# A change to a kernel

A Trainium2 kernel in Tile for eight cores. Each change is traced through the code before it is run; then its result is given, and at the end why.

## The inputs

From the reference program:

~~~python
kernel_name = 'mk_seq_postln_d1_jaxref_r8_36a04b'
_drawn_inputs = setup_float32
def setup_float32(seed: int=0):
    np.random.seed(seed)
    _w = jnp.asarray
    def _L0_attn_setup():
        import jax, jax.numpy as jnp
        import numpy as np
        B, S, D_IN = (2, 256, 128)
        D_OUT, H, WINDOW = (128, 16, 64)
        HD = D_OUT // H
        key = jax.random.key(0)
        k1, k2, k3, k4 = jax.random.split(key, 4)
        scale_in = 1.0 / np.sqrt(D_IN)
        scale_out = 1.0 / np.sqrt(D_OUT)
        return {'x': jax.random.normal(k1, (B, S, D_IN), dtype=jnp.float32), 'w_qkv': jax.random.normal(k2, (3 * D_OUT, D_IN), dtype=jnp.float32) * scale_in, 'w_out': jax.random.normal(k3, (D_OUT, D_OUT), dtype=jnp.float32) * scale_out, 'b_out': jax.random.normal(k4, (D_OUT,), dtype=jnp.float32) * scale_out}
    _L0_attn_in = _L0_attn_setup()
    def _L0_ffn_setup():
        import jax, jax.numpy as jnp
        import numpy as np
        B, S, H = (2, 128, 128)
        DFF = 256
        E = 8
        TOPK = 2
        def _expert_ffn(x, w1, b1, w2, b2, wg, bg, w3, b3):
            x1 = jnp.einsum('bsh,hf->bsf', x, w1) + b1
            x2 = jnp.einsum('bsh,hf->bsf', x, w2) + b2
            z = x1 * x2
            s = jax.nn.silu(jnp.einsum('bsf,fg->bsg', z, wg) + bg)
            return jnp.einsum('bsg,gh->bsh', s, w3) + b3
        key = jax.random.key(0)
        ks = jax.random.split(key, 12)
        sc = 0.02
        return {'x': jax.random.normal(ks[0], (B, S, H), jnp.float32), 'gate_w': jax.random.normal(ks[1], (H, E), jnp.float32) * sc, 'gate_b': jnp.zeros((E,), jnp.float32), 'w1': jax.random.normal(ks[2], (E, H, DFF), jnp.float32) * sc, 'b1': jnp.zeros((E, DFF), jnp.float32), 'w2': jax.random.normal(ks[3], (E, H, DFF), jnp.float32) * sc, 'b2': jnp.zeros((E, DFF), jnp.float32), 'wg': jax.random.normal(ks[4], (E, DFF, DFF), jnp.float32) * sc, 'bg': jnp.zeros((E, DFF), jnp.float32), 'w3': jax.random.normal(ks[5], (E, DFF, H), jnp.float32) * sc, 'b3': jnp.zeros((E, H), jnp.float32)}
    _L0_ffn_in = _L0_ffn_setup()
    _d = {'L0_attn_x': _L0_attn_in['x'], 'L0_attn_w_qkv': _L0_attn_in['w_qkv'], 'L0_attn_w_out': _L0_attn_in['w_out'], 'L0_attn_b_out': _L0_attn_in['b_out'], 'L0_ffn_gate_w': _L0_ffn_in['gate_w'], 'L0_ffn_gate_b': _L0_ffn_in['gate_b'], 'L0_ffn_w1': _L0_ffn_in['w1'], 'L0_ffn_b1': _L0_ffn_in['b1'], 'L0_ffn_w2': _L0_ffn_in['w2'], 'L0_ffn_b2': _L0_ffn_in['b2'], 'L0_ffn_wg': _L0_ffn_in['wg'], 'L0_ffn_bg': _L0_ffn_in['bg'], 'L0_ffn_w3': _L0_ffn_in['w3'], 'L0_ffn_b3': _L0_ffn_in['b3']}
    _x0 = _d['L0_attn_x']
    _d['L0_attn_x'] = jax.random.normal(jax.random.fold_in(jax.random.key(0), 1), (4, 512, 128), dtype=_x0.dtype)
    del _x0
    return _d
def setup_float32(seed=0):
    import zlib
    import numpy as np
    out = dict(_drawn_inputs(seed))
    spreads = {'L0_ffn_gate_b': (0.0, 0.1),
     'L0_ffn_b1': (0.0, 0.8),
     'L0_ffn_b2': (0.0, 0.8),
     'L0_ffn_bg': (0.0, 0.7),
     'L0_ffn_b3': (0.0, 0.8)}
    factors = {'L0_ffn_w1': 8.0, 'L0_ffn_w2': 8.0, 'L0_ffn_wg': 8.0, 'L0_ffn_w3': 4.668}
    for name, (base, spread) in spreads.items():
        noise = np.random.default_rng([zlib.crc32(name.encode()), seed]).standard_normal(out[name].shape)
        drawn = base * np.exp(spread * noise) if base else spread * noise
        out[name] = jnp.asarray(drawn.astype(out[name].dtype))
    for name, factor in factors.items():
        out[name] = (out[name] * factor).astype(out[name].dtype)
    return out
def setup_inputs():
    return {k: jnp.asarray(v).astype(jnp.bfloat16) for k, v in setup_float32(0).items()}
~~~

## The kernel

This version passes the check below.

~~~python
import numpy as np
import ml_dtypes
from concourse import bass, mybir
BF = mybir.dt.bfloat16
F32 = mybir.dt.float32
ACT = mybir.ActivationFunctionType
ALU = mybir.AluOpType
ET = mybir.EngineType
AX = mybir.AxisListType
NEG = -1.0e30
E = 8
def input_shard_spec():
    return {"L0_attn_x": (("core_a", "core_b"), None, None)}
def _constants():
    p = np.arange(128)
    ident = np.eye(128, dtype=np.float32)
    onehot = (p[:, None] % 32 == p[None, :] % 32).astype(np.float32)
    headsel = ((p[:, None] // 8) % 4 == np.arange(4)[None, :]).astype(np.float32)
    negsel = -((p[:, None] % 32) == np.arange(8)[None, :]).astype(np.float32)
    q = (p % 32)[:, None]
    j = np.arange(128)[None, :]
    gen_t = [np.where((j > 32 * qq + q) & (j <= 32 * qq + q + 64), 0.0, NEG) for qq in range(2)]
    common = np.concatenate([ident, onehot, headsel, negsel] + gen_t, axis=1)
    by_parity = []
    for par in range(2):
        cols = []
        k = np.arange(96)[None, :]
        for b in range(4):
            ok = (k > q) & (k <= q + 64)
            if par == 0:
                ok = ok & (32 * b - 64 + k >= 0)
            cols.append(np.where(ok, 0.0, NEG))
        for qq in range(2):
            ok = (j > 32 * qq + q) & (j <= 32 * qq + q + 64)
            if par == 0:
                ok = ok & (j >= 64)
            cols.append(np.where(ok, 0.0, NEG))
        by_parity.append(np.concatenate(cols, axis=1))
    return common.astype(ml_dtypes.bfloat16), np.stack(by_parity).astype(ml_dtypes.bfloat16)
def kernel(tc, ins, outs):
    nc = tc.nc
    out = outs[0]
    x = ins["L0_attn_x"]
    common_np, parity_np = _constants()
    common_d = nc.inline_tensor(common_np, name="attn_common")
    parity_d = nc.inline_tensor(parity_np, name="attn_parity")
    pid = nc.sync.partition_id()
    par = nc.sync.snap(pid & 1)
    with tc.sbuf_pool(name="sb", bufs=1) as sb, tc.sbuf_pool(name="wk", bufs=3) as wk, \
            tc.psum_pool(name="pa", bufs=4) as pa, tc.psum_pool(name="pb", bufs=4) as pb, \
            tc.manual_schedule(engines={ET.PE, ET.Activation, ET.DVE, ET.Pool}):
        def bank_a(dtype=F32, n=512):
            return pa.tile([128, n], dtype, name="psa", tag="psa")
        def bank_b(dtype=F32, n=512):
            return pb.tile([128, n], dtype, name="psb", tag="psb")
        def hi(ap):
            n = ap.shape[-1]
            return ap.bitcast(BF)[:, 1:2 * n:2]
        x_sb = sb.tile([128, 2, 128], BF, name="x_sb")
        halo = sb.tile([64, 128], BF, name="halo")
        cst = sb.tile([128, common_np.shape[1]], BF, name="cst")
        pcst = sb.tile([128, 640], BF, name="pcst")
        wqkv = sb.tile([128, 3, 128], BF, name="wqkv")
        wout = sb.tile([128, 128], BF, name="wout")
        bout = sb.tile([1, 128], BF, name="bout")
        brow = sb.tile([32, 128], BF, name="brow")
        bgrow = sb.tile([8, 256], BF, name="bgrow")
        gw = sb.tile([128, 8], BF, name="gw")
        gb = sb.tile([1, 8], BF, name="gb")
        b3 = sb.tile([8, 128], BF, name="b3")
        w1 = sb.tile([128, E, 256], BF, name="w1")
        w2 = sb.tile([128, E, 256], BF, name="w2")
        wg = sb.tile([128, E, 2, 256], BF, name="wg")
        w3 = sb.tile([128, E, 2, 128], BF, name="w3")
        nc.scalar.dma_start(out=wqkv[:], in_=ins["L0_attn_w_qkv"][:, :].rearrange("(t p) i -> p t i", p=128))
        nc.scalar.dma_start(out=cst[:], in_=common_d[:, :])
        nc.sync.dma_start(out=x_sb[:], in_=x[0, bass.ds(par * 256, 256), :].rearrange("(p c) f -> p c f", c=2))
        nc.sync.dma_start(out=halo[:], in_=x[0, 192:256, :])
        nc.sync.dma_start(out=pcst[:], in_=parity_d[bass.ds(par, 1), :, :].rearrange("o p f -> p (o f)"))
        nc.sync.dma_start(out=wout[:], in_=ins["L0_attn_w_out"][:, :])
        nc.sync.dma_start(out=bout[:], in_=ins["L0_attn_b_out"][:].unsqueeze(0))
        nc.sync.dma_start(out=brow[0:16, :], in_=ins["L0_ffn_b1"][:, :].rearrange("e (c p) -> (e c) p", c=2))
        nc.sync.dma_start(out=brow[16:32, :], in_=ins["L0_ffn_b2"][:, :].rearrange("e (c p) -> (e c) p", c=2))
        nc.sync.dma_start(out=bgrow[:], in_=ins["L0_ffn_bg"][:, :])
        nc.sync.dma_start(out=gw[:], in_=ins["L0_ffn_gate_w"][:, :])
        nc.sync.dma_start(out=gb[:], in_=ins["L0_ffn_gate_b"][:].unsqueeze(0))
        nc.sync.dma_start(out=b3[:], in_=ins["L0_ffn_b3"][:, :])
        for h in range(2):
            s = slice(4 * h, 4 * h + 4)
            nc.sync.dma_start(out=w1[:, s, :], in_=ins["L0_ffn_w1"][s, :, :].rearrange("e h f -> h e f"))
            nc.sync.dma_start(out=w2[:, s, :], in_=ins["L0_ffn_w2"][s, :, :].rearrange("e h f -> h e f"))
            nc.sync.dma_start(out=wg[:, s, :, :], in_=ins["L0_ffn_wg"][s, :, :].rearrange("e (k p) g -> p e k g", k=2))
            nc.sync.dma_start(out=w3[:, s, :, :], in_=ins["L0_ffn_w3"][s, :, :].rearrange("e (p k) h -> p e k h", k=2))
        ident = cst[:, 0:128]
        onehot = cst[:, 128:256]
        headsel = cst[:, 256:260]
        negsel = cst[:, 260:268]
        mask_t = cst[:, 268:524]
        mask_s0 = pcst[:, 0:384]
        mask_t0 = pcst[:, 384:640]
        ones = sb.tile([1, 128], BF, name="ones")
        nhalf = sb.tile([128, 2], F32, name="nhalf")
        m = sb.tile([128, 2, 2, 128], BF, name="m")
        zero = sb.tile([128, 512], BF, name="zero")
        identf = sb.tile([128, 128], F32, name="identf")
        gwf = sb.tile([128, 8], F32, name="gwf")
        Kh = sb.tile([128, 320], BF, name="Kh")
        nident = sb.tile([128, 128], BF, name="nident")
        Kl = sb.tile([128, 320], BF, name="Kl")
        Q32 = sb.tile([128, 8, 4, 32], F32, name="Q32")
        Ql = sb.tile([128, 8, 4, 32], BF, name="Ql")
        V32 = sb.tile([128, 4, 4, 33], F32, name="V32")
        Vl = sb.tile([128, 4, 4, 32], BF, name="Vl")
        Qh = hi(Q32[:].rearrange("p a b c -> p (a b c)")).rearrange("p (a b c) -> p a b c", a=8, b=4)
        Vh = hi(V32[:].rearrange("p a b c -> p (a b c)")).rearrange("p (a b c) -> p a b c", a=4, b=4)
        nc.vector.memset(zero[:], 0.0)
        nc.gpsimd.memset(m[:].rearrange("p a b c -> p (a b c)"), 0.0)
        nc.gpsimd.memset(V32[:, :, :, 32:33], 1.0)
        nc.gpsimd.memset(ones[:], 1.0)
        nc.gpsimd.memset(nhalf[:], -0.5)
        warm = sb.tile([128, 1], F32, name="warm")
        nc.scalar.activation(out=warm[:], in_=nhalf[:, 0:1], func=ACT.Exp)
        d_ps = bank_b()
        for _ in range(6):
            nc.tensor.matmul(d_ps[:], lhsT=zero[:, 0:128], rhs=zero[:], start=True, stop=True)
        nc.vector.tensor_scalar(out=nident[:], in0=ident, scalar1=-1.0, scalar2=None, op0=ALU.mult)
        wT = sb.tile([128, 3, 128], BF, name="wT")
        woT = sb.tile([128, 128], BF, name="woT")
        woP = sb.tile([128, 128], BF, name="woP")
        xT = sb.tile([128, 320], BF, name="xT")
        t_ps = bank_a(BF, 384)
        for t in range(3):
            nc.tensor.transpose(t_ps[:, t * 128:(t + 1) * 128], wqkv[:, t, :], ident)
        nc.scalar.copy(wT[:].rearrange("p a b -> p (a b)"), t_ps[:])
        x_ps = bank_a(BF, 320)
        for c in range(2):
            nc.tensor.transpose(x_ps[:, 64 + c * 128:64 + (c + 1) * 128], x_sb[:, c, :], ident)
        nc.tensor.transpose(x_ps[:, 0:64], halo[:], ident[0:64, 0:64])
        nc.vector.tensor_copy(xT[:, 64:320].rearrange("h (p c) -> h c p", c=2),
                              x_ps[:, 64:320].rearrange("h (c p) -> h c p", c=2))
        nc.scalar.copy(xT[:, 0:64], x_ps[:, 0:64])
        for _ in range(6):
            nc.tensor.matmul(d_ps[:, 0:128], lhsT=zero[:, 0:128], rhs=zero[:, 0:128], start=True, stop=True)
        rg = [slice(32 * g, 32 * g + 32) for g in range(4)]
        flat = lambda ap: ap.rearrange("p a b c -> p (a b c)")
        q_ps = bank_b()
        nc.tensor.matmul(q_ps[:, 0:256], lhsT=wT[:, 0, :], rhs=xT[:, 64:320], start=True, stop=True)
        k_ps = bank_b()
        nc.tensor.matmul(k_ps[:, 0:320], lhsT=wT[:, 1, :], rhs=xT[:], start=True, stop=True)
        nc.scalar.copy(Kh[:], k_ps[:, 0:320])
        nc.tensor.matmul(d_ps[:, 0:320], lhsT=wT[:, 1, :], rhs=xT[:], start=True, stop=False)
        def expand_q(H):
            b4 = slice(4 * H, 4 * H + 4)
            nc.vector.tensor_tensor(
                out=Q32[:, b4, :, :],
                in0=q_ps[:, 128 * H:128 * H + 128].rearrange("p (b q) -> p b q", b=4).unsqueeze(2).broadcast_to([128, 4, 4, 32]),
                in1=headsel.unsqueeze(1).unsqueeze(3).broadcast_to([128, 4, 4, 32]),
                op=ALU.mult)
            nc.gpsimd.tensor_tensor(out=flat(Ql[:, b4, :, :]), in0=flat(Q32[:, b4, :, :]), in1=flat(Qh[:, b4, :, :]),
                                    op=ALU.subtract)
        SP, ST, PV = {}, {}, {}
        def scores_mask(H, gs):
            for g in gs:
                SP[H, g] = bank_a()
            for g in gs:
                r = rg[g]
                mk = mask_s0[r, :] if H == 0 else mask_s0[r, 192:288].unsqueeze(1).broadcast_to([32, 4, 96])
                nc.tensor.matmul(SP[H, g][:, 0:384], lhsT=onehot[r, :], rhs=mk, start=True, stop=False)
        def scores(H, gs):
            for b in range(4):
                blk = 4 * H + b
                for g in gs:
                    r = rg[g]
                    nc.tensor.matmul(SP[H, g][:, 96 * b:96 * b + 96], lhsT=flat(Qh[r, blk:blk + 1, :, :]),
                                     rhs=Kh[r, 32 * blk:32 * blk + 96], start=False, stop=(b == 3))
        def rowmax(H, g):
            nc.vector.tensor_reduce(out=m[:, H, g // 2 if H == 0 else 0, 32 * g:32 * g + 4],
                                    in_=SP[H, g][:, 0:384].rearrange("p (b k) -> p b k", b=4),
                                    axis=AX.X, op=ALU.max)
        mT = sb.tile([128, 2, 128], BF, name="mT")
        def max_t(H, pr, where, at):
            m_ps = where[:, at:at + 64].bitcast(BF)
            nc.tensor.transpose(m_ps, m[:, H, pr, :], ident)
            rows = slice(64 * pr, 64 * pr + 64) if H == 0 else slice(0, 128)
            nc.scalar.copy(mT[rows, H, :], m_ps[rows, :])
        P32 = sb.tile([128, 2, 4, 512], F32, name="P32")
        Pl = sb.tile([128, 2, 4, 512], BF, name="Pl")
        def scores_t(H, gs, kk, qq_, first=False):
            if first:
                for g in gs:
                    ST[H, g] = bank_b() if H == 0 or g < 2 else bank_a()
            for b in range(2):
                B = 2 * H + b
                kw = slice(64 * B, 64 * B + 128)
                for g in gs:
                    r = rg[g]
                    nc.tensor.matmul(ST[H, g][:, 256 * b:256 * b + 256], lhsT=kk[r, kw],
                                     rhs=flat(qq_[r, 2 * B:2 * B + 2, :, :]), start=(b == 0 and first), stop=False)
        def mask_scores_t(H, gs):
            for b in range(2):
                mt = mask_t0 if 2 * H + b == 0 else mask_t
                for qq in range(2):
                    for g in gs:
                        r = rg[g]
                        nc.tensor.matmul(ST[H, g][:, 256 * b + 128 * qq:256 * b + 128 * qq + 128],
                                         lhsT=mt[r, 128 * qq:128 * qq + 128], rhs=onehot[r, :], start=False, stop=False)
        def sub_max(H, gs):
            for b in range(2):
                for qq in range(2):
                    for g in gs:
                        r = rg[g]
                        nc.tensor.matmul(ST[H, g][:, 256 * b + 128 * qq:256 * b + 128 * qq + 128],
                                         lhsT=negsel[r, 2 * b + qq:2 * b + qq + 1].broadcast_to([32, 128]), rhs=mT[r, H, :],
                                         start=False, stop=(b == 1 and qq == 1))
        def exps(H, g):
            nc.scalar.activation(out=P32[:, H, g, :], in_=ST[H, g][:], func=ACT.Exp, scale=float(1.0 / np.sqrt(8.0)))
        def plo(H, g, eng):
            eng.tensor_tensor(out=Pl[:, H, g, :], in0=P32[:, H, g, :], in1=hi(P32[:, H, g, :]), op=ALU.subtract)
        Cc = sb.tile([128, 8, 4, 8], F32, name="Cc")
        rd = sb.tile([128, 4, 8], F32, name="rd")
        ctxT = sb.tile([128, 256], F32, name="ctxT")
        ctxl = sb.tile([128, 256], BF, name="ctxl")
        ctxh = hi(ctxT[:])
        def pv_hi(H, gs):
            for g in gs:
                for b in range(2):
                    B = 2 * H + b
                    if g == 0:
                        PV[H, b] = bank_b() if H == 0 else bank_a()
                    for qq in range(2):
                        k = qq * 4 + g
                        ph = hi(P32[:, H, g, :])[:, 256 * b + 128 * qq:256 * b + 128 * qq + 128]
                        nc.tensor.matmul(PV[H, b][:, 33 * k:33 * k + 33], lhsT=ph, rhs=Vh[:, B, g, :], start=(k == 0), stop=False)
                        nc.tensor.matmul(PV[H, b][:, 33 * k:33 * k + 32], lhsT=ph, rhs=Vl[:, B, g, :], start=False, stop=False)
        def pv_lo(H, gs):
            for g in gs:
                for b in range(2):
                    for qq in range(2):
                        k = qq * 4 + g
                        nc.tensor.matmul(PV[H, b][:, 33 * k:33 * k + 33],
                                         lhsT=Pl[:, H, g, 256 * b + 128 * qq:256 * b + 128 * qq + 128],
                                         rhs=Vh[:, 2 * H + b, g, :], start=False, stop=(g == 3 and qq == 1))
        def ctx(H, by_act):
            pvv = [PV[H, b][:, 0:264].rearrange("p (k d) -> p k d", k=8) for b in range(2)]
            for b in range(2):
                B = 2 * H + b
                for h in range(by_act):
                    nc.scalar.copy(Cc[rg[h], 2 * B:2 * B + 2, :, :].rearrange("p a g d -> p (a g) d"),
                                   pvv[b][rg[h], :, 8 * h:8 * h + 8])
                nc.vector.reciprocal(rd[:, B, :].unsqueeze(2), pvv[b][:, :, 32:33])
                for h in range(by_act, 4):
                    r = rg[h]
                    nc.vector.tensor_tensor(
                        out=Cc[r, 2 * B:2 * B + 2, :, :].rearrange("p a g d -> p (a g) d"),
                        in0=pvv[b][r, :, 8 * h:8 * h + 8], in1=rd[r, B, :].unsqueeze(2).broadcast_to([32, 8, 8]), op=ALU.mult)
            if by_act:
                n = 32 * by_act
                cc_ = Cc[0:n, 4 * H:4 * H + 4, :, :].rearrange("p a g d -> p (a g) d")
                rr = rd[0:n, 2 * H:2 * H + 2, :].rearrange("p a k -> p (a k)").unsqueeze(2).broadcast_to([n, 16, 8])
                nc.vector.tensor_tensor(out=cc_, in0=cc_, in1=rr, op=ALU.mult)
            half = slice(128 * H, 128 * H + 128)
            nc.vector.transpose(ctxT[:, half], Cc[:, 4 * H:4 * H + 4, :, :].rearrange("p a g d -> p (a g d)"))
            nc.vector.tensor_tensor(out=ctxl[:, half], in0=ctxT[:, half], in1=ctxh[:, half], op=ALU.subtract)
        ALL, LO, HI = range(4), range(0, 2), range(2, 4)
        scores_mask(0, ALL)
        expand_q(0)
        v_ps = bank_b()
        for B in range(4):
            nc.tensor.matmul(v_ps[:, B * 128:(B + 1) * 128], lhsT=xT[:, 64 * B:64 * B + 128], rhs=wT[:, 2, :],
                             start=True, stop=True)
        nc.tensor.matmul(d_ps[:, 0:320], lhsT=nident[:], rhs=Kh[:], start=False, stop=True)
        nc.scalar.copy(Kl[:], d_ps[:, 0:320])
        nc.scalar.copy(V32[:, :, :, 0:32], v_ps[:].rearrange("p (b g d) -> p b g d", b=4, g=4))
        scores(0, ALL)
        expand_q(1)
        nc.gpsimd.tensor_tensor(out=Vl[:], in0=V32[:, :, :, 0:32], in1=Vh[:, :, :, 0:32], op=ALU.subtract)
        scores_t(0, ALL, Kh, Qh, first=True)
        mask_scores_t(0, ALL)
        scores_t(0, ALL, Kl, Qh)
        rowmax(0, 0)
        rowmax(0, 1)
        max_t(0, 0, SP[0, 1], 448)
        scores_mask(1, LO)
        scores(1, LO)
        scores_t(0, ALL, Kh, Ql)
        sub_max(0, LO)
        rowmax(0, 2)
        rowmax(0, 3)
        max_t(0, 1, SP[0, 3], 448)
        exps(0, 0)
        scores_mask(1, HI)
        scores(1, HI)
        sub_max(0, HI)
        rowmax(1, 0)
        rowmax(1, 1)
        rowmax(1, 2)
        rowmax(1, 3)
        exps(0, 1)
        plo(0, 0, nc.gpsimd)
        exps(0, 2)
        exps(0, 3)
        scores_t(1, ALL, Kh, Qh, first=True)
        mask_scores_t(1, ALL)
        scores_t(1, ALL, Kl, Qh)
        scores_t(1, ALL, Kh, Ql)
        max_t(1, 0, SP[1, 3], 448)
        sub_max(1, ALL)
        for g in ALL:
            exps(1, g)
        plo(0, 1, nc.gpsimd)
        plo(0, 2, nc.vector)
        plo(0, 3, nc.vector)
        pv_hi(0, ALL)
        pv_lo(0, ALL)
        plo(1, 0, nc.vector)
        plo(1, 1, nc.gpsimd)
        plo(1, 2, nc.vector)
        plo(1, 3, nc.vector)
        pv_hi(1, ALL)
        ctx(0, 4)
        bias = sb.tile([128, 48], F32, name="bias")
        wo_ps = bank_b(BF, 176)
        nc.gpsimd.tensor_copy(woP[:].rearrange("p (h g d) -> p h g d", h=4, g=4),
                              wout[:].rearrange("p (g h d) -> p h g d", h=4, g=4))
        nc.gpsimd.tensor_copy(identf[:], ident)
        nc.gpsimd.tensor_copy(gwf[:], gw[:])
        nc.tensor.transpose(wo_ps[:, 0:128], woP[:], ident)
        nc.tensor.transpose(wo_ps[:, 128:160], brow[:], ident[0:32, 0:32])
        for c in range(2):
            nc.tensor.transpose(wo_ps[:, 160 + 8 * c:168 + 8 * c], bgrow[:, c:256:2], ident[0:8, 0:8])
        nc.scalar.copy(woT[:], wo_ps[:, 0:128])
        nc.scalar.copy(bias[:], wo_ps[:, 128:176])
        pv_lo(1, ALL)
        ctx(1, 2)
        warm2 = sb.tile([128, 1], F32, name="warm2")
        nc.scalar.activation(out=warm2[:], in_=nhalf[:, 0:1], func=ACT.Silu)
        def layernorm(src, dst):
            st = wk.tile([128, 2, 6], F32, name="st")
            mv = wk.tile([128, 2, 2], F32, name="mv")
            rs = wk.tile([128, 2], F32, name="rs")
            ve = wk.tile([128, 2], F32, name="ve")
            for c in range(2):
                nc.vector.bn_stats(st[:, c, :], src[:, c, :])
            for c in range(2):
                nc.vector.bn_aggr(mv[:, c, :], st[:, c, :])
            nc.vector.tensor_scalar(out=ve[:], in0=mv[:, :, 1], scalar1=1e-5, scalar2=None, op0=ALU.add)
            nc.gpsimd.tensor_tensor(out=rs[:], in0=ve[:], in1=nhalf[:], op=ALU.pow)
            for c in range(2):
                nc.vector.tensor_scalar(out=dst[:, c, :], in0=src[:, c, :], scalar1=mv[:, c, 0:1],
                                        scalar2=rs[:, c:c + 1], op0=ALU.subtract, op1=ALU.mult)
        r_ps = bank_b()
        for c in range(2):
            o = r_ps[:, 128 * c:128 * c + 128]
            nc.tensor.matmul(o, lhsT=xT[:, 64 + c:320:2], rhs=ident, start=(c == 0), stop=False)
            nc.tensor.matmul(o, lhsT=ones[:], rhs=bout[:], start=False, stop=False)
        for c in range(2):
            o = r_ps[:, 128 * c:128 * c + 128]
            nc.tensor.matmul(o, lhsT=ctxh[:, c:256:2], rhs=woT[:], start=False, stop=False)
        for c in range(2):
            o = r_ps[:, 128 * c:128 * c + 128]
            nc.tensor.matmul(o, lhsT=ctxl[:, c:256:2], rhs=woT[:], start=False, stop=(c == 1))
        x1 = sb.tile([128, 2, 128], F32, name="x1")
        layernorm(r_ps[:, 0:256].rearrange("p (c f) -> p c f", c=2), x1)
        x1T = sb.tile([128, 256], BF, name="x1T")
        x1Tf = sb.tile([128, 256], F32, name="x1Tf")
        x1_ps = bank_b()
        for c in range(2):
            nc.tensor.transpose(x1_ps[:, 128 * c:128 * c + 128], x1[:, c, :], identf[:])
        nc.vector.tensor_copy(x1T[:], x1_ps[:, 0:256])
        nc.scalar.copy(x1Tf[:], x1_ps[:, 0:256])
        we = sb.tile([128, 2, 8], F32, name="we")
        acc = sb.tile([128, 2, 128], F32, name="acc")
        P1, P2, A1, Z, HP, S, Y = {}, {}, {}, {}, {}, {}, {}
        def up(e):
            P1[e], P2[e] = bank_a(), bank_a()
            for f in range(2):
                nc.tensor.matmul(P1[e][:, 256 * f:256 * f + 256], lhsT=w1[:, e, 128 * f:128 * f + 128], rhs=x1T[:], start=True, stop=True)
                nc.tensor.matmul(P2[e][:, 256 * f:256 * f + 256], lhsT=w2[:, e, 128 * f:128 * f + 128], rhs=x1T[:], start=True, stop=True)
        def up_bias(e):
            A1[e] = wk.tile([128, 2, 256], BF, name="a1")
            for f in range(2):
                nc.scalar.activation(out=A1[e][:, f, :], in_=P1[e][:, 256 * f:256 * f + 256], func=ACT.Identity,
                                     bias=bias[:, 2 * e + f:2 * e + f + 1])
        def prod(e):
            Z[e] = wk.tile([128, 2, 256], BF, name="z")
            for f in range(2):
                nc.vector.scalar_tensor_tensor(out=Z[e][:, f, :], in0=P2[e][:, 256 * f:256 * f + 256],
                                               scalar=bias[:, 16 + 2 * e + f:16 + 2 * e + f + 1], in1=A1[e][:, f, :],
                                               op0=ALU.add, op1=ALU.mult)
        def mid(e):
            HP[e] = bank_b()
            for gc in range(2):
                for k in range(2):
                    nc.tensor.matmul(HP[e][:, 256 * gc:256 * gc + 256], lhsT=wg[:, e, k, gc:256:2], rhs=Z[e][:, k, :],
                                     start=(k == 0), stop=(k == 1))
        def silu(e):
            S[e] = wk.tile([128, 2, 256], BF, name="s")
            for gc in range(2):
                nc.scalar.activation(out=S[e][:, gc, :], in_=HP[e][:, 256 * gc:256 * gc + 256], func=ACT.Silu,
                                     bias=bias[:, 32 + 8 * gc + e:33 + 8 * gc + e])
        def down(e):
            Y[e] = bank_b()
            for c in range(2):
                for gc in range(2):
                    nc.tensor.matmul(Y[e][:, 128 * c:128 * c + 128], lhsT=S[e][:, gc, 128 * c:128 * c + 128], rhs=w3[:, e, gc, :],
                                     start=(gc == 0), stop=(gc == 1))
        def combine(e):
            for c in range(2):
                nc.vector.scalar_tensor_tensor(out=acc[:, c, :], in0=Y[e][:, 128 * c:128 * c + 128],
                                               scalar=we[:, c, e:e + 1], in1=acc[:, c, :], op0=ALU.mult, op1=ALU.add)
        up(0)
        up_bias(0)
        prod(0)
        g_ps = bank_b()
        for c in range(2):
            nc.tensor.matmul(g_ps[:, 8 * c:8 * c + 8], lhsT=x1Tf[:, 128 * c:128 * c + 128], rhs=gwf[:], start=True, stop=False)
            nc.tensor.matmul(g_ps[:, 8 * c:8 * c + 8], lhsT=ones[:], rhs=gb[:], start=False, stop=True)
        up(1)
        up_bias(1)
        lg = sb.tile([128, 2, 8], F32, name="lg")
        nc.vector.tensor_copy(lg[:].rearrange("p c e -> p (c e)"), g_ps[:, 0:16])
        mx = sb.tile([128, 2, 8], F32, name="mx")
        for c in range(2):
            nc.vector.max(out=mx[:, c, :], in_=lg[:, c, :])
        df = sb.tile([128, 2], F32, name="df")
        nc.vector.tensor_tensor(out=df[:], in0=mx[:, :, 0], in1=mx[:, :, 1], op=ALU.subtract)
        th = sb.tile([128, 2], F32, name="th")
        nc.scalar.activation(out=th[:], in_=df[:], func=ACT.Tanh, scale=0.5)
        mid(0)
        silu(0)
        prod(1)
        ge = sb.tile([128, 2, 8], F32, name="ge")
        nc.vector.tensor_tensor(out=ge[:], in0=lg[:], in1=mx[:, :, 1:2].broadcast_to([128, 2, 8]), op=ALU.is_ge)
        nc.vector.tensor_tensor(out=we[:], in0=lg[:], in1=mx[:, :, 0:1].broadcast_to([128, 2, 8]), op=ALU.is_equal)
        p2 = sb.tile([128, 2], F32, name="p2")
        nc.vector.tensor_scalar(out=p2[:], in0=th[:], scalar1=-0.5, scalar2=0.5, op0=ALU.mult, op1=ALU.add)
        nc.vector.tensor_tensor(out=ge[:], in0=ge[:], in1=p2[:].unsqueeze(2).broadcast_to([128, 2, 8]), op=ALU.mult)
        nc.vector.tensor_tensor(out=we[:], in0=we[:], in1=th[:].unsqueeze(2).broadcast_to([128, 2, 8]), op=ALU.mult)
        nc.vector.tensor_tensor(out=we[:], in0=we[:], in1=ge[:], op=ALU.add)
        web = sb.tile([128, 2, 8], BF, name="web")
        nc.vector.tensor_copy(web[:], we[:])
        weT = sb.tile([8, 256], BF, name="weT")
        for e in range(E):
            if e + 2 < E:
                up(e + 2)
                up_bias(e + 2)
            if e + 1 < E:
                mid(e + 1)
                silu(e + 1)
            if e + 2 < E:
                prod(e + 2)
            if e == 0:
                w_ps = bank_b(BF, 256)
                for c in range(2):
                    nc.tensor.transpose(w_ps[0:8, 128 * c:128 * c + 128], web[:, c, :], ident)
                nc.vector.tensor_copy(weT[:], w_ps[0:8, :])
                a_ps = bank_b()
                for c in range(2):
                    nc.tensor.matmul(a_ps[:, 128 * c:128 * c + 128], lhsT=weT[:, 128 * c:128 * c + 128], rhs=b3[:], start=True, stop=True)
                nc.vector.tensor_tensor(out=acc[:].rearrange("p c f -> p (c f)"), in0=a_ps[:, 0:256],
                                        in1=x1[:].rearrange("p c f -> p (c f)"), op=ALU.add)
            down(e)
            combine(e)
        y = sb.tile([128, 2, 128], BF, name="y")
        layernorm(acc, y)
        every = sb.tile([128, 8, 2, 128], BF, name="every")
        with tc.collective(replica_groups=[list(range(8))], shared_outs=[every[:]], sems=1) as cc:
            (recv,) = cc.sems
            inc = cc.remote_dma_broadcast_einops(every[:].rearrange("p r c f -> p r (c f)"), y[:].rearrange("p c f -> p (c f)"),
                                                 remote_sem=recv, repeat="R p f -> S p R f")
            cc.wait_inc(recv, inc, acquire=[every[:]])
        nc.sync.dma_start(out=out[:, :, :].flatten().rearrange("(r p f) -> p r f", r=8, p=128),
                          in_=every[:].rearrange("p r c f -> p r (c f)"))
~~~

## The check

Each version is built for the chip and then run in the instruction-level simulator with its race detector on. The run must end, and the outputs must be finite and agree with the reference within bounds. A version can fail by a data race, a semaphore race, a deadlock, NaN or inf, wrong values, a read of memory that it has not written, or a refusal by the build. The simulator fills memory that was never written with NaN and refuses most reads of bytes that still belong to an earlier tile. Tile gives a tile its slot at its first write; tiles of one tag take their slots in the order in which the code first writes them, while other ready work may be reordered; a deadlock over slots is found when the kernel is built.

## Change 1, to the kernel above

~~~diff
--- before.py
+++ after.py
@@ -103,7 +103,6 @@
         m = sb.tile([128, 2, 2, 128], BF, name="m")
         zero = sb.tile([128, 512], BF, name="zero")
         identf = sb.tile([128, 128], F32, name="identf")
-        gwf = sb.tile([128, 8], F32, name="gwf")
         Kh = sb.tile([128, 320], BF, name="Kh")
         nident = sb.tile([128, 128], BF, name="nident")
         Kl = sb.tile([128, 320], BF, name="Kl")
@@ -147,7 +146,12 @@
         nc.tensor.matmul(q_ps[:, 0:256], lhsT=wT[:, 0, :], rhs=xT[:, 64:320], start=True, stop=True)
         k_ps = bank_b()
         nc.tensor.matmul(k_ps[:, 0:320], lhsT=wT[:, 1, :], rhs=xT[:], start=True, stop=True)
+        v_ps = bank_b()
+        for B in range(4):
+            nc.tensor.matmul(v_ps[:, B * 128:(B + 1) * 128], lhsT=xT[:, 64 * B:64 * B + 128], rhs=wT[:, 2, :],
+                             start=True, stop=True)
         nc.scalar.copy(Kh[:], k_ps[:, 0:320])
+        nc.scalar.copy(V32[:, :, :, 0:32], v_ps[:].rearrange("p (b g d) -> p b g d", b=4, g=4))
         nc.tensor.matmul(d_ps[:, 0:320], lhsT=wT[:, 1, :], rhs=xT[:], start=True, stop=False)
         def expand_q(H):
             b4 = slice(4 * H, 4 * H + 4)
@@ -240,37 +244,25 @@
                         nc.tensor.matmul(PV[H, b][:, 33 * k:33 * k + 33],
                                          lhsT=Pl[:, H, g, 256 * b + 128 * qq:256 * b + 128 * qq + 128],
                                          rhs=Vh[:, 2 * H + b, g, :], start=False, stop=(g == 3 and qq == 1))
-        def ctx(H, by_act):
-            pvv = [PV[H, b][:, 0:264].rearrange("p (k d) -> p k d", k=8) for b in range(2)]
-            for b in range(2):
-                B = 2 * H + b
-                for h in range(by_act):
-                    nc.scalar.copy(Cc[rg[h], 2 * B:2 * B + 2, :, :].rearrange("p a g d -> p (a g) d"),
-                                   pvv[b][rg[h], :, 8 * h:8 * h + 8])
-                nc.vector.reciprocal(rd[:, B, :].unsqueeze(2), pvv[b][:, :, 32:33])
-                for h in range(by_act, 4):
-                    r = rg[h]
-                    nc.vector.tensor_tensor(
-                        out=Cc[r, 2 * B:2 * B + 2, :, :].rearrange("p a g d -> p (a g) d"),
-                        in0=pvv[b][r, :, 8 * h:8 * h + 8], in1=rd[r, B, :].unsqueeze(2).broadcast_to([32, 8, 8]), op=ALU.mult)
-            if by_act:
-                n = 32 * by_act
-                cc_ = Cc[0:n, 4 * H:4 * H + 4, :, :].rearrange("p a g d -> p (a g) d")
-                rr = rd[0:n, 2 * H:2 * H + 2, :].rearrange("p a k -> p (a k)").unsqueeze(2).broadcast_to([n, 16, 8])
-                nc.vector.tensor_tensor(out=cc_, in0=cc_, in1=rr, op=ALU.mult)
+        def diag(H, b, h):
+            B = 2 * H + b
+            return (Cc[rg[h], 2 * B:2 * B + 2, :, :].rearrange("p a g d -> p (a g) d"),
+                    PV[H, b][rg[h], 0:264].rearrange("p (k d) -> p k d", k=8)[:, :, 8 * h:8 * h + 8])
+        def recips(H, b):
+            nc.vector.reciprocal(rd[:, 2 * H + b, :].unsqueeze(2), PV[H, b][:, 0:264].rearrange("p (k d) -> p k d", k=8)[:, :, 32:33])
+        def scale(eng, B0, B1):
+            cc_ = Cc[:, 2 * B0:2 * B1, :, :].rearrange("p a g d -> p (a g) d")
+            rr = rd[:, B0:B1, :].rearrange("p a k -> p (a k)").unsqueeze(2).broadcast_to([128, 8 * (B1 - B0), 8])
+            eng.tensor_tensor(out=cc_, in0=cc_, in1=rr, op=ALU.mult)
+        def ctx_t(H, eng):
             half = slice(128 * H, 128 * H + 128)
             nc.vector.transpose(ctxT[:, half], Cc[:, 4 * H:4 * H + 4, :, :].rearrange("p a g d -> p (a g d)"))
-            nc.vector.tensor_tensor(out=ctxl[:, half], in0=ctxT[:, half], in1=ctxh[:, half], op=ALU.subtract)
+            eng.tensor_tensor(out=ctxl[:, half], in0=ctxT[:, half], in1=ctxh[:, half], op=ALU.subtract)
         ALL, LO, HI = range(4), range(0, 2), range(2, 4)
         scores_mask(0, ALL)
         expand_q(0)
-        v_ps = bank_b()
-        for B in range(4):
-            nc.tensor.matmul(v_ps[:, B * 128:(B + 1) * 128], lhsT=xT[:, 64 * B:64 * B + 128], rhs=wT[:, 2, :],
-                             start=True, stop=True)
         nc.tensor.matmul(d_ps[:, 0:320], lhsT=nident[:], rhs=Kh[:], start=False, stop=True)
         nc.scalar.copy(Kl[:], d_ps[:, 0:320])
-        nc.scalar.copy(V32[:, :, :, 0:32], v_ps[:].rearrange("p (b g d) -> p b g d", b=4, g=4))
         scores(0, ALL)
         expand_q(1)
         nc.gpsimd.tensor_tensor(out=Vl[:], in0=V32[:, :, :, 0:32], in1=Vh[:, :, :, 0:32], op=ALU.subtract)
@@ -302,8 +294,8 @@
         scores_t(1, ALL, Kh, Qh, first=True)
         mask_scores_t(1, ALL)
         scores_t(1, ALL, Kl, Qh)
+        max_t(1, 0, SP[1, 3], 448)
         scores_t(1, ALL, Kh, Ql)
-        max_t(1, 0, SP[1, 3], 448)
         sub_max(1, ALL)
         for g in ALL:
             exps(1, g)
@@ -314,16 +306,19 @@
         pv_lo(0, ALL)
         plo(1, 0, nc.vector)
         plo(1, 1, nc.gpsimd)
+        nc.gpsimd.tensor_copy(woP[:].rearrange("p (h g d) -> p h g d", h=4, g=4),
+                              wout[:].rearrange("p (g h d) -> p h g d", h=4, g=4))
         plo(1, 2, nc.vector)
+        pv_hi(1, ALL)
+        for b in range(2):
+            recips(0, b)
+            for h in range(4):
+                nc.scalar.copy(*diag(0, b, h))
+        scale(nc.gpsimd, 0, 2)
         plo(1, 3, nc.vector)
-        pv_hi(1, ALL)
-        ctx(0, 4)
         bias = sb.tile([128, 48], F32, name="bias")
         wo_ps = bank_b(BF, 176)
-        nc.gpsimd.tensor_copy(woP[:].rearrange("p (h g d) -> p h g d", h=4, g=4),
-                              wout[:].rearrange("p (g h d) -> p h g d", h=4, g=4))
         nc.gpsimd.tensor_copy(identf[:], ident)
-        nc.gpsimd.tensor_copy(gwf[:], gw[:])
         nc.tensor.transpose(wo_ps[:, 0:128], woP[:], ident)
         nc.tensor.transpose(wo_ps[:, 128:160], brow[:], ident[0:32, 0:32])
         for c in range(2):
@@ -331,28 +326,34 @@
         nc.scalar.copy(woT[:], wo_ps[:, 0:128])
         nc.scalar.copy(bias[:], wo_ps[:, 128:176])
         pv_lo(1, ALL)
-        ctx(1, 2)
+        r_ps = bank_b()
+        for c in range(2):
+            o = r_ps[:, 128 * c:128 * c + 128]
+            nc.tensor.matmul(o, lhsT=xT[:, 64 + c:320:2], rhs=ident, start=(c == 0), stop=False)
+            nc.tensor.matmul(o, lhsT=ones[:], rhs=bout[:], start=False, stop=False)
+        ctx_t(0, nc.gpsimd)
+        recips(1, 0)
+        recips(1, 1)
+        for h in range(4):
+            nc.scalar.copy(*diag(1, 0, h))
+            dst, src = diag(1, 1, h)
+            nc.vector.tensor_tensor(out=dst, in0=src, in1=rd[rg[h], 3, :].unsqueeze(2).broadcast_to([32, 8, 8]), op=ALU.mult)
         warm2 = sb.tile([128, 1], F32, name="warm2")
         nc.scalar.activation(out=warm2[:], in_=nhalf[:, 0:1], func=ACT.Silu)
+        scale(nc.vector, 2, 3)
+        ctx_t(1, nc.vector)
         def layernorm(src, dst):
             st = wk.tile([128, 2, 6], F32, name="st")
             mv = wk.tile([128, 2, 2], F32, name="mv")
             rs = wk.tile([128, 2], F32, name="rs")
-            ve = wk.tile([128, 2], F32, name="ve")
             for c in range(2):
                 nc.vector.bn_stats(st[:, c, :], src[:, c, :])
             for c in range(2):
                 nc.vector.bn_aggr(mv[:, c, :], st[:, c, :])
-            nc.vector.tensor_scalar(out=ve[:], in0=mv[:, :, 1], scalar1=1e-5, scalar2=None, op0=ALU.add)
-            nc.gpsimd.tensor_tensor(out=rs[:], in0=ve[:], in1=nhalf[:], op=ALU.pow)
+            nc.gpsimd.tensor_scalar(out=rs[:], in0=mv[:, :, 1], scalar1=1e-5, scalar2=-0.5, op0=ALU.add, op1=ALU.pow)
             for c in range(2):
                 nc.vector.tensor_scalar(out=dst[:, c, :], in0=src[:, c, :], scalar1=mv[:, c, 0:1],
                                         scalar2=rs[:, c:c + 1], op0=ALU.subtract, op1=ALU.mult)
-        r_ps = bank_b()
-        for c in range(2):
-            o = r_ps[:, 128 * c:128 * c + 128]
-            nc.tensor.matmul(o, lhsT=xT[:, 64 + c:320:2], rhs=ident, start=(c == 0), stop=False)
-            nc.tensor.matmul(o, lhsT=ones[:], rhs=bout[:], start=False, stop=False)
         for c in range(2):
             o = r_ps[:, 128 * c:128 * c + 128]
             nc.tensor.matmul(o, lhsT=ctxh[:, c:256:2], rhs=woT[:], start=False, stop=False)
@@ -362,12 +363,12 @@
         x1 = sb.tile([128, 2, 128], F32, name="x1")
         layernorm(r_ps[:, 0:256].rearrange("p (c f) -> p c f", c=2), x1)
         x1T = sb.tile([128, 256], BF, name="x1T")
-        x1Tf = sb.tile([128, 256], F32, name="x1Tf")
+        x1Tl = sb.tile([128, 256], BF, name="x1Tl")
         x1_ps = bank_b()
         for c in range(2):
             nc.tensor.transpose(x1_ps[:, 128 * c:128 * c + 128], x1[:, c, :], identf[:])
         nc.vector.tensor_copy(x1T[:], x1_ps[:, 0:256])
-        nc.scalar.copy(x1Tf[:], x1_ps[:, 0:256])
+        nc.vector.tensor_tensor(out=x1Tl[:], in0=x1_ps[:, 0:256], in1=x1T[:], op=ALU.subtract)
         we = sb.tile([128, 2, 8], F32, name="we")
         acc = sb.tile([128, 2, 128], F32, name="acc")
         P1, P2, A1, Z, HP, S, Y = {}, {}, {}, {}, {}, {}, {}
@@ -399,24 +400,38 @@
                 nc.scalar.activation(out=S[e][:, gc, :], in_=HP[e][:, 256 * gc:256 * gc + 256], func=ACT.Silu,
                                      bias=bias[:, 32 + 8 * gc + e:33 + 8 * gc + e])
         def down(e):
-            Y[e] = bank_b()
+            if e % 2 == 0:
+                Y[e // 2] = bank_b()
             for c in range(2):
+                o = Y[e // 2][:, 256 * (e % 2) + 128 * c:256 * (e % 2) + 128 * c + 128]
                 for gc in range(2):
-                    nc.tensor.matmul(Y[e][:, 128 * c:128 * c + 128], lhsT=S[e][:, gc, 128 * c:128 * c + 128], rhs=w3[:, e, gc, :],
+                    nc.tensor.matmul(o, lhsT=S[e][:, gc, 128 * c:128 * c + 128], rhs=w3[:, e, gc, :],
                                      start=(gc == 0), stop=(gc == 1))
+        def combine_pair(i):
+            T = wk.tile([128, 2, 2, 128], F32, name="yw")
+            nc.vector.tensor_tensor(out=T[:], in0=Y[i][:].rearrange("p (e c f) -> p e c f", e=2, c=2),
+                                    in1=we[:, :, 2 * i:2 * i + 2].rearrange("p c e -> p e c").unsqueeze(3).broadcast_to([128, 2, 2, 128]),
+                                    op=ALU.mult)
+            for j in range(2):
+                nc.gpsimd.tensor_tensor(out=acc[:], in0=acc[:], in1=T[:, j, :, :], op=ALU.add)
         def combine(e):
             for c in range(2):
-                nc.vector.scalar_tensor_tensor(out=acc[:, c, :], in0=Y[e][:, 128 * c:128 * c + 128],
+                nc.vector.scalar_tensor_tensor(out=acc[:, c, :], in0=Y[e // 2][:, 256 * (e % 2) + 128 * c:256 * (e % 2) + 128 * c + 128],
                                                scalar=we[:, c, e:e + 1], in1=acc[:, c, :], op0=ALU.mult, op1=ALU.add)
         up(0)
         up_bias(0)
+        up(1)
+        up_bias(1)
         prod(0)
         g_ps = bank_b()
         for c in range(2):
-            nc.tensor.matmul(g_ps[:, 8 * c:8 * c + 8], lhsT=x1Tf[:, 128 * c:128 * c + 128], rhs=gwf[:], start=True, stop=False)
+            t = slice(128 * c, 128 * c + 128)
+            nc.tensor.matmul(g_ps[:, 8 * c:8 * c + 8], lhsT=x1T[:, t], rhs=gw[:], start=True, stop=False)
+            nc.tensor.matmul(g_ps[:, 8 * c:8 * c + 8], lhsT=x1Tl[:, t], rhs=gw[:], start=False, stop=False)
             nc.tensor.matmul(g_ps[:, 8 * c:8 * c + 8], lhsT=ones[:], rhs=gb[:], start=False, stop=True)
-        up(1)
-        up_bias(1)
+        mid(0)
+        silu(0)
+        prod(1)
         lg = sb.tile([128, 2, 8], F32, name="lg")
         nc.vector.tensor_copy(lg[:].rearrange("p c e -> p (c e)"), g_ps[:, 0:16])
         mx = sb.tile([128, 2, 8], F32, name="mx")
@@ -425,31 +440,34 @@
         df = sb.tile([128, 2], F32, name="df")
         nc.vector.tensor_tensor(out=df[:], in0=mx[:, :, 0], in1=mx[:, :, 1], op=ALU.subtract)
         th = sb.tile([128, 2], F32, name="th")
+        up(2)
+        up_bias(2)
         nc.scalar.activation(out=th[:], in_=df[:], func=ACT.Tanh, scale=0.5)
-        mid(0)
-        silu(0)
-        prod(1)
+        mid(1)
+        silu(1)
+        prod(2)
         ge = sb.tile([128, 2, 8], F32, name="ge")
-        nc.vector.tensor_tensor(out=ge[:], in0=lg[:], in1=mx[:, :, 1:2].broadcast_to([128, 2, 8]), op=ALU.is_ge)
-        nc.vector.tensor_tensor(out=we[:], in0=lg[:], in1=mx[:, :, 0:1].broadcast_to([128, 2, 8]), op=ALU.is_equal)
+        nc.gpsimd.tensor_tensor(out=ge[:], in0=lg[:], in1=mx[:, :, 1:2].broadcast_to([128, 2, 8]), op=ALU.is_ge)
+        nc.gpsimd.tensor_tensor(out=we[:], in0=lg[:], in1=mx[:, :, 0:1].broadcast_to([128, 2, 8]), op=ALU.is_equal)
         p2 = sb.tile([128, 2], F32, name="p2")
-        nc.vector.tensor_scalar(out=p2[:], in0=th[:], scalar1=-0.5, scalar2=0.5, op0=ALU.mult, op1=ALU.add)
-        nc.vector.tensor_tensor(out=ge[:], in0=ge[:], in1=p2[:].unsqueeze(2).broadcast_to([128, 2, 8]), op=ALU.mult)
-        nc.vector.tensor_tensor(out=we[:], in0=we[:], in1=th[:].unsqueeze(2).broadcast_to([128, 2, 8]), op=ALU.mult)
-        nc.vector.tensor_tensor(out=we[:], in0=we[:], in1=ge[:], op=ALU.add)
+        nc.gpsimd.tensor_scalar(out=p2[:], in0=th[:], scalar1=-0.5, scalar2=0.5, op0=ALU.mult, op1=ALU.add)
+        nc.gpsimd.tensor_tensor(out=ge[:], in0=ge[:], in1=p2[:].unsqueeze(2).broadcast_to([128, 2, 8]), op=ALU.mult)
+        nc.gpsimd.tensor_tensor(out=we[:], in0=we[:], in1=th[:].unsqueeze(2).broadcast_to([128, 2, 8]), op=ALU.mult)
+        nc.gpsimd.tensor_tensor(out=we[:], in0=we[:], in1=ge[:], op=ALU.add)
         web = sb.tile([128, 2, 8], BF, name="web")
-        nc.vector.tensor_copy(web[:], we[:])
+        nc.gpsimd.tensor_copy(web[:], we[:])
         weT = sb.tile([8, 256], BF, name="weT")
         for e in range(E):
+            if e + 3 < E:
+                up(e + 3)
+                up_bias(e + 3)
             if e + 2 < E:
-                up(e + 2)
-                up_bias(e + 2)
-            if e + 1 < E:
-                mid(e + 1)
-                silu(e + 1)
-            if e + 2 < E:
-                prod(e + 2)
+                mid(e + 2)
+                silu(e + 2)
+            if e + 3 < E:
+                prod(e + 3)
             if e == 0:
+                down(0)
                 w_ps = bank_b(BF, 256)
                 for c in range(2):
                     nc.tensor.transpose(w_ps[0:8, 128 * c:128 * c + 128], web[:, c, :], ident)
@@ -459,8 +477,12 @@
                     nc.tensor.matmul(a_ps[:, 128 * c:128 * c + 128], lhsT=weT[:, 128 * c:128 * c + 128], rhs=b3[:], start=True, stop=True)
                 nc.vector.tensor_tensor(out=acc[:].rearrange("p c f -> p (c f)"), in0=a_ps[:, 0:256],
                                         in1=x1[:].rearrange("p c f -> p (c f)"), op=ALU.add)
-            down(e)
-            combine(e)
+            else:
+                down(e)
+            if e >= 6:
+                combine(e)
+            elif e % 2 == 1:
+                combine_pair(e // 2)
         y = sb.tile([128, 2, 128], BF, name="y")
         layernorm(acc, y)
         every = sb.tile([128, 8, 2, 128], BF, name="every")
~~~

### Trace

1. Hunks in order.
 (a) `gwf` is removed.
 (b) `v_ps` (pb) and its V32 copy move up, behind `k_ps`.
 (c) `ctx` is split into `diag`, `recips`, `scale`, `ctx_t`; these touch Cc, rd, ctxT, ctxl, PV banks.
 (d) The old `v_ps` block is removed.
 (e) `max_t(1, 0, SP[1, 3], 448)` goes ahead of the Kh/Ql pass.
 (f) woP copy, `pv_hi(1)`, the context of H=0 and `plo(1,3)` are reordered.
 (g) `r_ps` opens before the context of H=1; Silu warm-up moves; layernorm uses one Pool `tensor_scalar`.
 (h) x1Tf becomes the pair x1T and x1Tl (bf16).
 (i) `Y` holds two experts per bank; `combine_pair` with wk tag `yw` is new.
 (j) The gate runs on gw in bf16; `up`, `mid`, `prod` run one expert further ahead; gate arithmetic moves to Pool; the loop shifts.

2. pb slots, early part. First writes run d_ps, q_ps, k_ps, v_ps: four tiles, four slots. ST[0,0..3] need all four back. Readers: Kl copy for d_ps, `expand_q(1)` for q_ps, Kh copy for k_ps, V32 copy for v_ps. Each is written ahead of `scores_t(0, ALL, Kh, Qh, first=True)`, so no PE instruction waits on a later one. The d_ps group opens with start=True, stop=False and closes with the nident product; no other matmul enters that bank between, so the bits survive.

3. Does V32 have all its bytes? Columns 0:32 come from the ACT copy, column 32 from the Pool memset; Vl reads 0:32 after the copy. The names and ranges match.

4. Moved `max_t`. It reads m[:,1,0,:], filled by rowmax(1,0..3), all earlier. It overwrites SP[1,3] columns 448:512, while scores sit in 0:384 and were reduced already. `sub_max(1, ALL)` remains behind it. ST[1,2] and ST[1,3] use pa slots of SP[1,0] and SP[1,1], whose only readers are rowmax(1,0) and (1,1). PV[1,0] and PV[1,1] take those of SP[1,2] and SP[1,3], closed by rowmax and max_t.

5. `pv_hi(1)` before `plo(1, 3)`: it reads P32, Vh, Vl, no Pl. `pv_lo(1)` reads Pl[:,1,3] and comes later than plo(1,3). The group opens at k=0 only, other k find bits clear and overwrite; that order is intact.

6. Context H=0. `recips(0, b)` writes rd[:,0..1,:]; `diag` copies 32-partition diagonal blocks into Cc[:,0:4]. Four h values cover 128 partitions, so `scale(nc.gpsimd, 0, 2)` reads only written bytes: Cc[:,0:4] as [128,16,8], rd[:,0:2] as 16 values broadcast over 8. Index a·4+g with a=2B+qq equals 8B+k, k=qq*4+g, so reciprocals line up. All operands are SBUF, which matters because the Trainium skill's PSUM page bars GpSimd from PSUM.

7. Context H=1. Batch 2: ACT copies, then `scale(nc.vector, 2, 3)`: Cc[:,4:6] and rd[:,2:3], 8 each. Batch 3: DVE multiplies by rd[rg[h],3,:] directly with one PSUM input. Is any block scaled twice or never? Batch 2 once, batch 3 once, batches 0 and 1 once. ctx_t(1) follows both.

8. pb slots, middle. Before wo_ps the holders are ST[1,0], ST[1,1], PV[0,0], PV[0,1]. exps(1,0), exps(1,1) free two, for wo_ps and r_ps. recips/diag of H=0 free the PV pair, for x1_ps and g_ps. Then HP[0] needs wo_ps freed: woT and bias copies precede. HP[1] needs r_ps freed: layernorm precedes. HP[2] needs x1_ps freed: x1T and x1Tl precede. g_ps stays until the lg copy, which precedes Y[0].

9. r_ps bits: c=0 starts, c=1 overwrites clear bits, the ctxh and ctxl matmuls add, and nothing else starts in the bank. The layernorm read comes after stop.

10. Layernorm: Pool computes (mv[:, :, 1]+1e-5)^-0.5 into rs, [128,2] from a stride-2 SBUF view. The values are those of the removed add and pow. No `ve` reader remains.

11. Gate precision. x1T is rounded, x1Tl = x1_ps − x1T with one PSUM input. gw is already bf16, so gwf carried no extra bits. Residual error is near 2^-17 of x1, against logits of about 0.2; a changed top-two choice is improbable. Per c the group runs start, add, stop; the c=1 start clears bits of a finished group, and the data remains. No reference to gwf or x1Tf is left.

12. pa slots in the pipeline. P1/P2[0] follow ST[1,2..3]; P1/P2[1] follow PV[1,0..1], read before. up(2) needs experts 0: up_bias(0), prod(0) precede. Trip e=0: up(3) needs prod(1). Trip e=2: up(5) needs prod(3), from trip 0. Last trip with up is e=4: up(7) needs prod(5). All are earlier.

13. wk slots, three each. S: silu(0), silu(1), silu(2) are live together at e=0, then down(0) frees one, and silu(3) at e=1 takes it; at e=5, silu(7) needs S[4], down(4) ran at e=4. Exactly three, no fourth. Z[3] needs mid(0); A1[3] needs prod(0). Both are earlier.

14. Y banks. Y[0] opens at down(0), columns 0:256; down(1) fills 256:512. Its start=True clears bits over the bank, and the Trainium skill's PSUM page says the clear touches bits, not data, so down(0)'s finished sums hold. During e=0 the pb tiles first written are HP[2], Y[0], w_ps and a_ps: four; HP[3] at e=1 needs one freed, and silu(2) precedes. Pairs 0, 1, 2 close at e=1, 3, 5; e=6 and 7 use combine on Y[3]. Each expert is counted once.

15. At e=6 DVE reads Y[3] 0:256, then PE writes 256:512 in the same bank. Both belong to one tile, accesses of two engines to one bank are ordered, so no collision.

16. combine_pair shapes: T [128,2,2,128], `we` viewed as p e c with a zero step, three free dims. T is 2 KiB a slot. Pool then adds T[:,j] into acc; acc was first written by the a_ps add at e=0, and combine(6) follows Pool's last add by a tracked dependency. `we` is complete before the e=0 trip.

17. Engine order cycles? ACT: up_bias(2), Tanh, silu(1). Tanh needs df, which DVE issues after prod(1), needing only up_bias(1). PE's w_ps transposes need web from Pool, which needs lg, mx, th, all earlier. No loop. Pool's is_ge, is_equal and two-op tensor_scalar take fp32 SBUF operands; whether the builder limits them the Trainium skill does not say, and pow on Pool is in the passing code.

18. Weighing: no fault found. The riskiest new access is the second half of Y[i] beginning with start=True over a bank that holds unread sums; the matched `stop=(gc == 1)` of the first half closes it, along with S at three of three slots. Forecast: the version should pass, with small doubt over the Pool operations.

Verdict before the run: it passes the check (chance of passing: 88 in 100).

### Result

The version was refused by the build.

~~~text
AssertionError: tensor_scalar on nc.gpsimd: op0=add and op1=pow must each be one of bypass, add, subtract, mult, max, min, is_equal, is_gt, is_ge, is_le, is_lt, the Pool engine's TENSOR_SCALAR op set (neuron-cc: NCC_IXCG966 "Instruction engine check failed (Pool)"; a bit-vector op pair is a Vector-engine-only form there, NCC_IBIR766). not_equal and the bit-vector ops run on nc.vector.tensor_scalar; divide, pow, mod and abs_max on neither engine's tensor_scalar
~~~

## Trying a fix

The message names a `tensor_scalar` on `nc.gpsimd` with `op0=add` and `op1=pow`, and lists the operations Pool's form admits. `add` is among them, `pow` is not, and the text adds that `pow` is on neither engine's `tensor_scalar`. Only the new line in `layernorm` has that pair, and both calls of `layernorm` emit it. Step 17 took `pow` on Pool as proven, but the passing kernel used it in `tensor_tensor`, with `nhalf` as the exponent. A repair has to supply the power through that form; moving the fused line to Vector would be refused too. The addition can stay on Pool, since a lone `add` is in the list, so the Vector step remains removed. The other new Pool `tensor_scalar`, for `p2`, uses `mult` and `add`, both listed.

~~~diff
--- before.py
+++ after.py
@@ -351,5 +351,6 @@
             for c in range(2):
                 nc.vector.bn_aggr(mv[:, c, :], st[:, c, :])
-            nc.gpsimd.tensor_scalar(out=rs[:], in0=mv[:, :, 1], scalar1=1e-5, scalar2=-0.5, op0=ALU.add, op1=ALU.pow)
+            nc.gpsimd.tensor_scalar(out=rs[:], in0=mv[:, :, 1], scalar1=1e-5, scalar2=None, op0=ALU.add)
+            nc.gpsimd.tensor_tensor(out=rs[:], in0=rs[:], in1=nhalf[:], op=ALU.pow)
             for c in range(2):
                 nc.vector.tensor_scalar(out=dst[:, c, :], in0=src[:, c, :], scalar1=mv[:, c, 0:1],
~~~

The addition uses a listed operation, and the power uses the `tensor_tensor` form that the passing kernel built. `rs` and `nhalf` are both [128, 2] in fp32, and the in-place step reads each element before replacing it, on the same partitions. No tile or slot is added. The remaining risk is a fault that this refusal hid, above all `is_ge` and `is_equal` in Pool's `tensor_tensor`; the slot counts and PSUM groups hold when recounted, so passing is likely. Chance of passing: 85 in 100.

The patched version was refused by the build.

~~~text
AssertionError: tensor_tensor on nc.gpsimd: is_ge with in0 dt.float32, in1 dt.float32 and out dt.float32 has no Pool-engine datapath: with a floating-point out the Pool engine runs only pow, or add, subtract and mult on floating-point inputs (neuron-cc: NCC_IBIR766 "the Pool engine only supports pow/add/subtract/mult for float TensorTensor", or NCC_IXCG966 / NCC_IXCG083 when in0 is a 32- or 64-bit integer); use nc.vector.tensor_tensor
~~~

### A second try, on top of the first

The first fault is gone: the build now accepts the power in `layernorm` and stops at one that it had hidden. The message names a `tensor_tensor` on `nc.gpsimd` with `is_ge` and three fp32 operands. With a floating-point output, Pool runs only `pow`, `add`, `subtract` and `mult` there. The change moved the gate arithmetic to Pool, and its line for `ge` compares `lg` with `mx[:, :, 1:2]`. The next line, for `we`, has the same slip with `is_equal`. The list with `is_ge` and `is_equal` in the first message was that of `tensor_scalar`. A repair has to supply both comparisons from Vector, as the message says and the passing kernel did. The products, the sum, `p2` and the copy to `web` use admitted forms, so they stay on Pool.

~~~diff
--- before.py
+++ after.py
@@ -449,6 +449,6 @@
         prod(2)
         ge = sb.tile([128, 2, 8], F32, name="ge")
-        nc.gpsimd.tensor_tensor(out=ge[:], in0=lg[:], in1=mx[:, :, 1:2].broadcast_to([128, 2, 8]), op=ALU.is_ge)
-        nc.gpsimd.tensor_tensor(out=we[:], in0=lg[:], in1=mx[:, :, 0:1].broadcast_to([128, 2, 8]), op=ALU.is_equal)
+        nc.vector.tensor_tensor(out=ge[:], in0=lg[:], in1=mx[:, :, 1:2].broadcast_to([128, 2, 8]), op=ALU.is_ge)
+        nc.vector.tensor_tensor(out=we[:], in0=lg[:], in1=mx[:, :, 0:1].broadcast_to([128, 2, 8]), op=ALU.is_equal)
         p2 = sb.tile([128, 2], F32, name="p2")
         nc.gpsimd.tensor_scalar(out=p2[:], in0=th[:], scalar1=-0.5, scalar2=0.5, op0=ALU.mult, op1=ALU.add)
~~~

Both comparisons return to the engine that ran them in the passing kernel, and every Pool `tensor_tensor` left in the change is `mult`, `add`, `subtract` or `pow`. On Vector they stand behind `prod(2)` and read `lg` and `mx`, written earlier on Vector, so no cycle arises. Pool's products wait for `ge` and `we` through tracked dependencies. The remaining risk is a later fault in the new pair combine or in the order of the banks; none was found on recounting. Chance of passing: 88 in 100.

The patched version passed the check.

The run confirms that the build takes both patched places and that outputs, races and slots hold; the patched version was not run on a chip. The patch cures both faults for the check. It gives up the fused step on Pool and the two comparisons there, while the rest of the gate arithmetic stays on Pool. No run tested the Vector comparisons without the split power. Both tries say what a repair "has to" do, which is stricter than the messages. They only refuse the two forms: the first message's list admits `is_ge` and `is_equal` in a Pool `tensor_scalar`, and no run tried the comparisons in that form.

## Why change 1 failed

Two rules decide the case, and both come from the messages: the build checks the ops of a Pool instruction by that instruction's form. Pool's `tensor_scalar` has one op set, which lacks `pow`. Its `tensor_tensor` with a floating-point output has another, which has `pow` and lacks the comparisons. Before the change the power ran as a `tensor_tensor` against `nhalf`, and both comparisons ran on Vector.

On a chip. The build refuses this version, so no program exists and nothing reaches a chip.

The trace in hindsight. Step 10 visited the power's line and checked its view, its result and the readers of `ve`: "The values are those of the removed add and pow." Whether `pow` may be an op of a Pool `tensor_scalar` was not asked there.

Step 17 did raise the question, for the two-op `tensor_scalar` and for `is_ge` and `is_equal`, then set against it that "pow on Pool is in the passing code". That code has `op=ALU.pow` only on `nc.gpsimd.tensor_tensor`, with the exponent as a tensor `nhalf`, and it runs both comparisons on `nc.vector`. So it vouched for neither new form. Both doubts of step 17 were real: the second run refused `is_ge`. An op newly moved to Pool, with no printed line to vouch for it, should have weighed against a chance of 88.

Step 18 ranks the Y bank as the riskiest access and leaves the Pool operations as "small doubt". The slot recounts in steps 2, 8, 12 and 13 hold against the code, and the patched version passed with those orders unchanged.

To carry over. When a change moves an op to another instruction or another engine, such as a `tensor_tensor` power into a `tensor_scalar` or a comparison from Vector to Pool, check it against the op set of that instruction on that engine, for the dtypes of its inputs and output. The same op passing under another instruction or on another engine does not settle it.
